# Causal masking of the row-maximum pass in the softmax attention phase moved from TensorE to VectorE, with the VectorE batch loop written out

A Trainium2 kernel in raw Bass, reviewed for correctness before it was run.

## The reference

~~~python
import numpy as np
import jax
import jax.numpy as jnp
def _softmax(x, axis=-1):
    return jax.nn.softmax(x, axis=axis)
def _gelu(x):
    return jax.nn.gelu(x, approximate=True)
def _silu(x):
    return jax.nn.silu(x)
def _sigmoid(x):
    return jax.nn.sigmoid(x)
def _layernorm(x, axis=-1, eps=1e-05):
    m = jnp.mean(x, axis=axis, keepdims=True)
    v = jnp.var(x, axis=axis, keepdims=True)
    return (x - m) / jnp.sqrt(v + eps)
def _scatter_add(tgt, idx, src, axis=0):
    return tgt.at[idx].add(src)
def _segment_sum(src, seg, n):
    return jax.ops.segment_sum(src, seg, n)
kernel_name = 'mk_decoder_postln_d1_seqx_r4_4b5d56'
def setup_inputs(seed: int=0):
    np.random.seed(seed)
    _w = jnp.asarray
    def _rec_inputs():
        import jax
        import jax.numpy as jnp
        _rk = jax.random.key(seed)
        x = 7.22e-05 + 1 * jax.random.normal(jax.random.fold_in(_rk, 1), (4, 1024, 256), jnp.float32)
        _lenS = 1024 - jax.random.randint(jax.random.fold_in(_rk, 7), (4,), 0, max(1, 1024 // 4) + 1, jnp.int32)
        _lenS2 = 154 - jax.random.randint(jax.random.fold_in(_rk, 8), (4,), 0, max(1, 154 // 4) + 1, jnp.int32)
        _ctx_1024P = jax.random.normal(jax.random.fold_in(_rk, 11), (4, 16, 256), jnp.float32)
        _ctx_1024c = jax.random.dirichlet(jax.random.fold_in(_rk, 511), 0.3 * jnp.ones((16,), jnp.float32), (4, 154))
        _ctx_1024t = jnp.einsum('bsk,bkd->bsd', _ctx_1024c, _ctx_1024P)
        _ctx_1024t = _ctx_1024t * jax.lax.rsqrt(jnp.mean(jnp.square(_ctx_1024t)) + 1e-12) * 0.953939
        ctx_1024 = 0.000227908 + 0.99994 * (_ctx_1024t + 0.3 * jax.random.normal(jax.random.fold_in(_rk, 611), (4, 154, 256), jnp.float32))
        return (x, ctx_1024)
    x, ctx_1024 = _rec_inputs()
    def _L0_attn_setup():
        import jax, jax.numpy as jnp
        import numpy as np
        import math
        N_HEAD = 16
        EPS = 1e-06
        def _phi(x, omega):
            m = omega.shape[1]
            proj = jnp.einsum('bhtd,dm->bhtm', x, omega)
            norm_sq_half = 0.5 * jnp.sum(x * x, axis=-1, keepdims=True)
            return jnp.exp(proj - norm_sq_half) / math.sqrt(m)
        key = jax.random.key(seed)
        ks = jax.random.split(key, 4)
        B, T, C = (2, 256, 256)
        d_h, m = (C // N_HEAD, 128)
        x = jax.random.normal(ks[0], (B, T, C), dtype=jnp.float32)
        W_attn = jax.random.normal(ks[1], (C, 3 * C), dtype=jnp.float32) * (1.0 / math.sqrt(C))
        b_attn = jnp.zeros((3 * C,), dtype=jnp.float32)
        W_proj = jax.random.normal(ks[2], (C, C), dtype=jnp.float32) * (1.0 / math.sqrt(C))
        b_proj = jnp.zeros((C,), dtype=jnp.float32)
        omega = jax.random.normal(ks[3], (d_h, m), dtype=jnp.float32)
        return {'x': x, 'W_attn': W_attn, 'b_attn': b_attn, 'W_proj': W_proj, 'b_proj': b_proj, 'omega': omega}
    _L0_attn_all = _L0_attn_setup()
    _L0_attn_in = {k: v for k, v in _L0_attn_all.items() if k in ('W_attn', 'b_attn', 'W_proj', 'b_proj', 'omega')}
    del _L0_attn_all
    def _L0_xattn_setup():
        import jax, jax.numpy as jnp
        import numpy as np
        EMBED_DIM = 256
        N_HEAD = 16
        HEAD_DIM = EMBED_DIM // N_HEAD
        key = jax.random.key(seed)
        k1, k2, k3, k4, k5, k6 = jax.random.split(key, 6)
        B, T, MEM = (4, 512, 64)
        x = jax.random.normal(k1, (B, T, EMBED_DIM), dtype=jnp.float32)
        ext_mem = jax.random.normal(k2, (B, MEM, EMBED_DIM), dtype=jnp.float32)
        W_attn = jax.random.normal(k3, (EMBED_DIM, 3 * EMBED_DIM), dtype=jnp.float32) / np.sqrt(EMBED_DIM)
        b_attn = jax.random.normal(k4, (3 * EMBED_DIM,), dtype=jnp.float32) * 0.02
        W_proj = jax.random.normal(k5, (EMBED_DIM, EMBED_DIM), dtype=jnp.float32) / np.sqrt(EMBED_DIM)
        b_proj = jax.random.normal(k6, (EMBED_DIM,), dtype=jnp.float32) * 0.02
        return {'x': x, 'ext_mem': ext_mem, 'W_attn': W_attn, 'b_attn': b_attn, 'W_proj': W_proj, 'b_proj': b_proj}
    _L0_xattn_all = _L0_xattn_setup()
    _L0_xattn_in = {k: v for k, v in _L0_xattn_all.items() if k in ('W_attn', 'b_attn', 'W_proj', 'b_proj')}
    del _L0_xattn_all
    def _L0_ffn_setup():
        import jax, jax.numpy as jnp
        import numpy as np
        B, S, H = (1, 512, 256)
        E, K = (16, 4)
        G, TG = (4, 2)
        I_MOE = 128
        N_SH = 2
        SCALE = 2.5
        def _mlp(x, gw, uw, dw):
            return jax.nn.silu(x @ gw.T) * (x @ uw.T) @ dw.T
        def _route(x2d, router_weight, e_bias):
            T = x2d.shape[0]
            scores = jax.nn.sigmoid(x2d @ router_weight.T)
            sc = scores + e_bias[None, :]
            group_scores = jnp.sum(jax.lax.top_k(sc.reshape(T, G, E // G), 2)[0], axis=-1)
            _, gidx = jax.lax.top_k(group_scores, TG)
            gmask = jnp.zeros((T, G), sc.dtype).at[jnp.arange(T)[:, None], gidx].set(1.0)
            smask = jnp.repeat(gmask, E // G, axis=1)
            masked = jnp.where(smask > 0, sc, 0.0)
            _, tidx = jax.lax.top_k(masked, K)
            tw = jnp.take_along_axis(scores, tidx, axis=1)
            tw = tw / (jnp.sum(tw, axis=-1, keepdims=True) + 1e-20)
            tw = tw * SCALE
            return (tidx, tw)
        def _moe_forward(hidden_states, router_weight, e_bias, gate_w, up_w, down_w, sh_gate_w, sh_up_w, sh_down_w):
            orig_shape = hidden_states.shape
            x = hidden_states.reshape(-1, H)
            T = x.shape[0]
            tidx, tw = _route(x, router_weight, e_bias)
            g = jnp.einsum('th,eih->tei', x, gate_w)
            u = jnp.einsum('th,eih->tei', x, up_w)
            h = jax.nn.silu(g) * u
            yo = jnp.einsum('tei,ehi->teh', h, down_w)
            combine = jnp.zeros((T, E), tw.dtype).at[jnp.arange(T)[:, None], tidx].add(tw)
            routed = jnp.einsum('te,teh->th', combine, yo)
            shared = _mlp(hidden_states.reshape(-1, H), sh_gate_w, sh_up_w, sh_down_w)
            return (routed + shared).reshape(orig_shape)
        key = jax.random.key(seed)
        ks = jax.random.split(key, 9)
        s = 0.02
        return {'hidden_states': jax.random.normal(ks[0], (B, S, H), jnp.float32), 'router_weight': jax.random.normal(ks[1], (E, H), jnp.float32) * s, 'e_bias': jnp.zeros((E,), jnp.float32), 'gate_w': jax.random.normal(ks[2], (E, I_MOE, H), jnp.float32) * s, 'up_w': jax.random.normal(ks[3], (E, I_MOE, H), jnp.float32) * s, 'down_w': jax.random.normal(ks[4], (E, H, I_MOE), jnp.float32) * s, 'sh_gate_w': jax.random.normal(ks[5], (N_SH * I_MOE, H), jnp.float32) * s, 'sh_up_w': jax.random.normal(ks[6], (N_SH * I_MOE, H), jnp.float32) * s, 'sh_down_w': jax.random.normal(ks[7], (H, N_SH * I_MOE), jnp.float32) * s}
    _L0_ffn_all = _L0_ffn_setup()
    _L0_ffn_in = {k: v for k, v in _L0_ffn_all.items() if k in ('router_weight', 'e_bias', 'gate_w', 'up_w', 'down_w', 'sh_gate_w', 'sh_up_w', 'sh_down_w')}
    del _L0_ffn_all
    return {'x': x, 'ctx_1024': ctx_1024, 'L0_attn_W_attn': _L0_attn_in['W_attn'], 'L0_attn_b_attn': _L0_attn_in['b_attn'], 'L0_attn_W_proj': _L0_attn_in['W_proj'], 'L0_attn_b_proj': _L0_attn_in['b_proj'], 'L0_attn_omega': _L0_attn_in['omega'], 'L0_xattn_W_attn': _L0_xattn_in['W_attn'], 'L0_xattn_b_attn': _L0_xattn_in['b_attn'], 'L0_xattn_W_proj': _L0_xattn_in['W_proj'], 'L0_xattn_b_proj': _L0_xattn_in['b_proj'], 'L0_ffn_router_weight': _L0_ffn_in['router_weight'], 'L0_ffn_e_bias': _L0_ffn_in['e_bias'], 'L0_ffn_gate_w': _L0_ffn_in['gate_w'], 'L0_ffn_up_w': _L0_ffn_in['up_w'], 'L0_ffn_down_w': _L0_ffn_in['down_w'], 'L0_ffn_sh_gate_w': _L0_ffn_in['sh_gate_w'], 'L0_ffn_sh_up_w': _L0_ffn_in['sh_up_w'], 'L0_ffn_sh_down_w': _L0_ffn_in['sh_down_w']}
def reference(x, ctx_1024, L0_attn_W_attn, L0_attn_b_attn, L0_attn_W_proj, L0_attn_b_proj, L0_attn_omega, L0_xattn_W_attn, L0_xattn_b_attn, L0_xattn_W_proj, L0_xattn_b_proj, L0_ffn_router_weight, L0_ffn_e_bias, L0_ffn_gate_w, L0_ffn_up_w, L0_ffn_down_w, L0_ffn_sh_gate_w, L0_ffn_sh_up_w, L0_ffn_sh_down_w):
    import jax
    import jax.numpy as jnp
    def _L0_attn_ref(x, W_attn, b_attn, W_proj, b_proj, omega):
        import jax, jax.numpy as jnp
        import numpy as np
        import math
        N_HEAD = 16
        EPS = 1e-06
        def _phi(x, omega):
            m = omega.shape[1]
            proj = jnp.einsum('bhtd,dm->bhtm', x, omega)
            norm_sq_half = 0.5 * jnp.sum(x * x, axis=-1, keepdims=True)
            return jnp.exp(proj - norm_sq_half) / math.sqrt(m)
        B, T, C = x.shape
        nh = N_HEAD
        d_h = C // nh
        qkv = x @ W_attn + b_attn
        q, k, v = jnp.split(qkv, 3, axis=-1)
        q = q.reshape(B, T, nh, d_h).transpose(0, 2, 1, 3)
        k = k.reshape(B, T, nh, d_h).transpose(0, 2, 1, 3)
        v = v.reshape(B, T, nh, d_h).transpose(0, 2, 1, 3)
        scale = 1.0 / math.sqrt(d_h)
        q = q * scale
        k = k * scale
        phi_q = _phi(q, omega)
        phi_k = _phi(k, omega)
        kv = phi_k[..., :, None] * v[..., None, :]
        S = jnp.cumsum(kv, axis=2)
        Z = jnp.cumsum(phi_k, axis=2)
        num = jnp.einsum('bhtm,bhtmd->bhtd', phi_q, S)
        den = jnp.einsum('bhtm,bhtm->bht', phi_q, Z)[..., None] + EPS
        y = num / den
        y = y.transpose(0, 2, 1, 3).reshape(B, T, C)
        return y @ W_proj + b_proj
    def _L0_xattn_ref(x, ext_mem, W_attn, b_attn, W_proj, b_proj):
        import jax, jax.numpy as jnp
        import numpy as np
        EMBED_DIM = 256
        N_HEAD = 16
        HEAD_DIM = EMBED_DIM // N_HEAD
        B, T, C = x.shape
        qkv = x @ W_attn + b_attn
        q, k, v = jnp.split(qkv, 3, axis=2)
        to_heads = lambda t: t.reshape(B, -1, N_HEAD, HEAD_DIM).transpose(0, 2, 1, 3)
        q, k, v = (to_heads(q), to_heads(k), to_heads(v))
        mem_k = to_heads(ext_mem)
        k = jnp.concatenate([mem_k, k], axis=2)
        v = jnp.concatenate([mem_k, v], axis=2)
        mem_len = k.shape[2] - T
        att = jnp.einsum('bhtd,bhsd->bhts', q, k) * (1.0 / np.sqrt(HEAD_DIM))
        causal = jnp.tril(jnp.ones((T, T), dtype=bool))
        full_mask = jnp.concatenate([jnp.ones((T, mem_len), dtype=bool), causal], axis=1)
        att = jnp.where(full_mask[None, None], att, -jnp.inf)
        att = jax.nn.softmax(att, axis=-1)
        y = jnp.einsum('bhts,bhsd->bhtd', att, v)
        y = y.transpose(0, 2, 1, 3).reshape(B, T, C)
        return y @ W_proj + b_proj
    def _L0_ffn_ref(hidden_states, router_weight, e_bias, gate_w, up_w, down_w, sh_gate_w, sh_up_w, sh_down_w):
        import jax, jax.numpy as jnp
        import numpy as np
        B, S, H = (1, 512, 256)
        E, K = (16, 4)
        G, TG = (4, 2)
        I_MOE = 128
        N_SH = 2
        SCALE = 2.5
        def _mlp(x, gw, uw, dw):
            return jax.nn.silu(x @ gw.T) * (x @ uw.T) @ dw.T
        def _route(x2d, router_weight, e_bias):
            T = x2d.shape[0]
            scores = jax.nn.sigmoid(x2d @ router_weight.T)
            sc = scores + e_bias[None, :]
            group_scores = jnp.sum(jax.lax.top_k(sc.reshape(T, G, E // G), 2)[0], axis=-1)
            _, gidx = jax.lax.top_k(group_scores, TG)
            gmask = jnp.zeros((T, G), sc.dtype).at[jnp.arange(T)[:, None], gidx].set(1.0)
            smask = jnp.repeat(gmask, E // G, axis=1)
            masked = jnp.where(smask > 0, sc, 0.0)
            _, tidx = jax.lax.top_k(masked, K)
            tw = jnp.take_along_axis(scores, tidx, axis=1)
            tw = tw / (jnp.sum(tw, axis=-1, keepdims=True) + 1e-20)
            tw = tw * SCALE
            return (tidx, tw)
        def _moe_forward(hidden_states, router_weight, e_bias, gate_w, up_w, down_w, sh_gate_w, sh_up_w, sh_down_w):
            orig_shape = hidden_states.shape
            x = hidden_states.reshape(-1, H)
            T = x.shape[0]
            tidx, tw = _route(x, router_weight, e_bias)
            g = jnp.einsum('th,eih->tei', x, gate_w)
            u = jnp.einsum('th,eih->tei', x, up_w)
            h = jax.nn.silu(g) * u
            yo = jnp.einsum('tei,ehi->teh', h, down_w)
            combine = jnp.zeros((T, E), tw.dtype).at[jnp.arange(T)[:, None], tidx].add(tw)
            routed = jnp.einsum('te,teh->th', combine, yo)
            shared = _mlp(hidden_states.reshape(-1, H), sh_gate_w, sh_up_w, sh_down_w)
            return (routed + shared).reshape(orig_shape)
        return _moe_forward(hidden_states, router_weight, e_bias, gate_w, up_w, down_w, sh_gate_w, sh_up_w, sh_down_w)
    x = _layernorm(x + _L0_attn_ref(x, L0_attn_W_attn, L0_attn_b_attn, L0_attn_W_proj, L0_attn_b_proj, L0_attn_omega), axis=-1)
    x = _layernorm(x + _L0_xattn_ref(x, ctx_1024, L0_xattn_W_attn, L0_xattn_b_attn, L0_xattn_W_proj, L0_xattn_b_proj), axis=-1)
    x = _layernorm(x + _L0_ffn_ref(x, L0_ffn_router_weight, L0_ffn_e_bias, L0_ffn_gate_w, L0_ffn_up_w, L0_ffn_down_w, L0_ffn_sh_gate_w, L0_ffn_sh_up_w, L0_ffn_sh_down_w), axis=-1)
    return x
_drawn_inputs = setup_inputs
def setup_inputs(seed=0):
    import zlib
    import numpy as np
    out = dict(_drawn_inputs(seed))
    spreads = {'L0_attn_b_attn': (0.0, 0.1), 'L0_attn_b_proj': (0.0, 0.1), 'L0_ffn_e_bias': (0.0, 0.489)}
    factors = {'L0_attn_omega': 2.992,
     'L0_xattn_b_attn': 3.822,
     'L0_xattn_b_proj': 2.794,
     'L0_ffn_router_weight': 8.0,
     'L0_ffn_gate_w': 3.823,
     'L0_ffn_up_w': 3.754,
     'L0_ffn_down_w': 3.775,
     'L0_ffn_sh_gate_w': 3.394,
     'L0_ffn_sh_up_w': 3.361,
     'L0_ffn_sh_down_w': 3.374}
    for name, (base, spread) in spreads.items():
        noise = np.random.default_rng([zlib.crc32(name.encode()), seed]).standard_normal(out[name].shape)
        drawn = base * np.exp(spread * noise) if base else spread * noise
        out[name] = jnp.asarray(drawn.astype(out[name].dtype))
    for name, factor in factors.items():
        out[name] = (out[name] * factor).astype(out[name].dtype)
    return out
~~~

## The kernel before

This version passed the check below.

Parts that the change does not touch are left out, as marked.

~~~python
from contextlib import ExitStack
import concourse.bass as bass
from concourse import mybir
F32 = mybir.dt.float32
BF16 = mybir.dt.bfloat16
F32R = mybir.dt.float32r
ALU = mybir.AluOpType
ACT = mybir.ActivationFunctionType
AX = mybir.AxisListType
B, T, C = 4, 1024, 256
HEADS, HD = 16, 16
FEAT = 128
MEM = 154
EXPERTS, SHARED, INNER = 16, 2, 128
ALL_EXPERTS = EXPERTS + SHARED
TOPK, GROUPS, TOP_GROUPS, ROUTE_SCALE = 4, 4, 2, 2.5
LN_EPS = 1e-5
DEN_EPS = 1e-6
P = 128
TILE = 512
HALVES = T // TILE
CT = C // P
TB = TILE // P
QUADS = HEADS // 4
NQ = B * QUADS
BLOCKS = T // P
V1 = HD + 1
VW = 4 * V1
PARTS = 3
LEFT = ((0, 3, 0, 1), (3, 2, 1, 1), (5, 1, 2, 1))
RIGHT = ((0, 3, 0, 3), (3, 2, 0, 2), (5, 1, 0, 1))
SIX = 6
STACK = SIX * HD
STACK1 = STACK + PARTS
START = 1
BIG = 3.0e38
MEMR = MEM - P
MEMW = P + 32
class Phase:
# ... lines 40 to 49 left out
    def sb(self, name, shape, dt=F32):
        return self.ctx.enter_context(self.nc.sbuf_tensor(f"{self.name}_{name}", shape, dt))
    def ps(self, name, shape, dt=F32):
        return self.ctx.enter_context(self.nc.psum_tensor(f"{self.name}_{name}", shape, dt))
    def sem(self, name):
        self.held.append(self.nc.alloc_semaphore(f"{self.name}_{name}"))
        return self.held[-1]
    def chain_sem(self):
        self.held.append(self.nc.alloc_semaphore(f"{self.name}_chain"))
# ... lines 59 to 68 left out
class Chain:
    def __init__(self, eng, sem):
        self.eng, self.sem, self.n = eng, sem, 0
    def restart(self):
        self.eng.sem_clear(self.sem)
        self.n = 0
# ... lines 75 to 78 left out
QUAD_ROWS = 4 * HD
def load_stack(eng, dst, parts, quad, order, sem):
    for first, count, part, n in order:
        src = parts[part:part + n, bass.ds(quad * QUAD_ROWS, QUAD_ROWS)].rearrange("r (d h) t -> r d (h t)", d=HD)
        if n < count:
            src = src.broadcast_to([count, *src.shape[1:]])
        eng.dma_start(dst[first * HD:(first + count) * HD].rearrange("p h t -> p (h t)"), src).then_inc(sem, 16)
def three_passes(nc, out, left, right, start, stop):
    nc.tensor.matmul(out, left[0], right[1], start=start, stop=False)
    nc.tensor.matmul(out, left[1], right[0], start=False, stop=False)
    return nc.tensor.matmul(out, left[0], right[0], start=False, stop=stop)
def project(nc, io):
    xT, w_d, bT_d, bv_d, v_out = io["xT1"], io["w1"], io["bT1"], io["bv1"], io["v"]
    out = (io["q_parts"], io["k_parts"])
    NS = 2 * CT
    n_tiles = B * C // P
    with Phase(nc, "pj") as ph:
# ... lines 96 to 140 left out
        def _(sp):
# ... lines 142 to 146 left out
            def batch_row(b):
                for half in range(HALVES):
# ... lines 149 to 153 left out
                    for t in range(TB):
                        rows = v_out.rearrange("(i t) w -> i t w", t=T)[bass.ds(b * QUADS, QUADS),
                                                                        half * TILE + t * P:half * TILE + (t + 1) * P]
                        sp.dma_start(rows.rearrange("g t w -> t g w"),
                                     v[:, half, t].rearrange("p (g h) d -> p g (h d)", g=QUADS)).then_inc(v_out_sem[half], 16)
                    sp.wait_ge(n_split, b * HALVES + half + 1 + START)
                    sp.dma_start(io["norms"][:, bass.ds(b * 2 * HEADS, 2 * HEADS), cols].rearrange("n h t -> h n t"),
# ... lines 161 to 292 left out
def linear_attention(nc, io):
    SLOTS = QUADS
    ROUNDS = NQ // SLOTS
    with Phase(nc, "la") as ph:
# ... lines 297 to 321 left out
        LOADS = 9
        N_CONST = 5
# ... lines 324 to 329 left out
        def _(sp):
            ph.start(sp)
            for first, count, part, n in RIGHT:
                src = io["omega_parts"][part:part + n]
                sp.dma_start(omega[first * HD:(first + count) * HD, :], src).then_inc(consts_in, 16)
            sp.dma_start(cap[:, :, :], io["cap"]).then_inc(consts_in, 16)
            sp.dma_start(ident[:, :], io["ident"]).then_inc(consts_in, 16)
            def load(kk, pr):
                heads = bass.ds(kk * HEADS + pr * 4, 4)
                for side, (dst, stored_parts) in enumerate(((q[pr], io["q_parts"]), (k[pr], io["k_parts"]))):
                    load_stack(sp, dst, stored_parts, kk * SLOTS + pr, LEFT, landed[pr])
                    sp.dma_start(dst[STACK:STACK1], io["norms"].rearrange("n (h s) t -> n h s t", s=2)[:, heads, side]).then_inc(landed[pr], 16)
                sp.dma_start(v[pr][:, :, :], io["v"][bass.ds(kk * (SLOTS * T) + pr * T, T)]
                             .rearrange("(n p) w -> p n w", p=P)).then_inc(landed[pr], 16)
# ... lines 344 to 357 left out
        def _(pe):
            pe.wait_ge(consts_in, 16 * N_CONST + START)
            pe.wait_ge(cleared, 3 + START)
            def features(kk, pr, c):
                if c == 0:
# ... lines 363 to 365 left out
                nc.tensor.matmul(ps_kT[:, :, :], omega[:, :], k[pr][:, :, cols],
                                 start=True, stop=True).then_inc(kT_ps, 1)
                pe.wait_ge(qT_done, step(kk, pr, c) + START)
                nc.tensor.matmul(ps_qT[:, :, :], omega[:, :], q[pr][:, :, cols],
                                 start=True, stop=True).then_inc(qT_ps, 1)
                if c < BLOCKS - 1:
                    pe.wait_ge(k_done, state_step(kk, pr, c) + START)
                    for j in range(4):
                        last = nc.tensor.matmul(ps_k[:, j], k[pr][:, j, cols], omega[:, :], start=True, stop=True)
                    last.then_inc(k_ps, 1)
            def quad(kk, pr, following):
                for c in range(BLOCKS):
                    d = c % 2
# ... lines 379 to 408 left out
                    if c < BLOCKS - 1:
                        pe.wait_ge(stateT_done, state_step(kk, pr, c) + 1 + START)
                        pe.wait_ge(state_done, state_step(kk, pr, c) + START)
                        nc.tensor.transpose(ps_state[:, 0:P], stateT[:, :], ident[:, :]).then_inc(state_ps, 1)
            features(0, 0, 0)
            with pe.Fori(0, ROUNDS - 1) as kk:
# ... lines 415 to 419 left out
        def _(act):
# ... lines 421 to 426 left out
            def exp_k(kk, pr, c):
                act.wait_ge(k_ps, state_step(kk, pr, c) + 1 + START)
                nc.scalar.activation(phi_k[:, c % 2], ps_k[:, :, :], ACT.Exp).then_inc(k_done, 1)
            def quad(kk, pr, following):
                for c in range(BLOCKS - 1):
                    exps(kk, pr, c + 1)
# ... lines 433 to 445 left out
        def _(dve):
            nc.vector.memset(omega[STACK:STACK1, :], 1.0).then_inc(cleared, 1)
            nc.vector.memset(ps_y[:, :], 0.0).then_inc(cleared, 1)
            nc.vector.memset(ps_stateT[:, :], 0.0).then_inc(cleared, 1)
            dve.wait_ge(consts_in, 16 * N_CONST + START)
            with dve.Fori(0, ROUNDS) as kk:
# ... lines 452 to 472 left out
def close_attention(nc, io, stage, weights=None):
# ... lines 474 to 476 left out
    AHEAD = 1 if on else 2
    out = (io["q_parts"], io["k_parts"])
    NS = 2 * CT
    with Phase(nc, f"cl{stage}") as ph:
# ... lines 481 to 528 left out
        N_CONST = 6 if on else 4
        LOADS = 5
# ... lines 531 to 556 left out
        def _(sp):
# ... lines 558 to 566 left out
            sp.dma_start(bias[:, :, :], io[f"bo{stage}"]).then_inc(consts_in, 16)
            sp.dma_start(ident[:, :], io["ident"]).then_inc(consts_in, 16)
            if on:
                sp.dma_start(w_qkv[:, :, :], io["w2"].rearrange("(a p) n -> p a n", p=P)).then_inc(consts_in, 16)
# ... lines 571 to 580 left out
            def batch_row(b, more):
                for half in range(HALVES):
# ... lines 583 to 597 left out
                    for t in range(TB):
                        rows = io["v"].rearrange("(i t) w -> i t w", t=T)[bass.ds(b * QUADS, QUADS),
                                                                          half * TILE + t * P:half * TILE + (t + 1) * P]
                        sp.dma_start(rows.rearrange("g t w -> t g w"),
                                     v[:, half, t].rearrange("p (g h) d -> p g (h d)", g=QUADS)).then_inc(v_out[half], 16)
            with sp.Fori(0, B - 1) as b:
                batch_row(b, True)
# ... lines 605 to 616 left out
        def _(pool):
# ... lines 618 to 623 left out
            def inputs(b, half):
# ... lines 625 to 630 left out
                nc.gpsimd.tensor_tensor(yn[:, half], y[:, half], inv[:, half], ALU.mult).then_inc(scaled, 1)
                nc.gpsimd.tensor_tensor(xb[:, half], x[:, half], bias[:, :, :], ALU.add).then_inc(biased, 1)
            def root(b, half):
                pool.wait_ge(var_ready, tile(b, half) + 1 + START)
# ... lines 635 to 648 left out
        def _(pe):
# ... lines 650 to 680 left out
            def turn_scores(b, half):
# ... lines 682 to 686 left out
                last.then_inc(s_ps, 1)
            def row(b, first, more):
                for half in range(HALVES):
                    pe.wait_ge(normed[half], b + 1 + START)
                    pe.wait_ge(t_done, tile(b, half) + START)
                    for a in range(CT):
                        for t in range(TB):
                            last = nc.tensor.transpose(ps_t[:, a, t * P:(t + 1) * P], xn[:, half, t, a * P:(a + 1) * P], ident[:, :])
                    last.then_inc(t_ps, 1)
                    if not on and not (first and half == 0):
                        turn_scores(*((b, 0) if half else (b - 1, 1)))
                    row_ahead, half_ahead = (half + AHEAD) // HALVES, (half + AHEAD) % HALVES
# ... lines 699 to 704 left out
            for half in range(AHEAD):
                out_project(0, half)
            row(0, True, True)
            with pe.Fori(1, B - 1) as b:
                row(b, False, True)
            row(B - 1, False, False)
            if not on:
                turn_scores(B - 1, 1)
        @blk.scalar
        def _(act):
# ... lines 715 to 719 left out
            if not on:
                act.wait_ge(cleared, 1 + START)
            def store_scores(b, half):
                n = tile(b, half)
# ... lines 724 to 727 left out
                act.dma_start(io["score"][bass.ds(b * T + half * TILE, TILE)].rearrange("(n p) e -> p n e", p=P),
                              score[:, half]).then_inc(scores_out[half], 16)
            def row(b, first, more):
                for half in range(HALVES):
                    n = tile(b, half)
# ... lines 733 to 738 left out
                    if not on:
                        if not (first and half == 0):
                            store_scores(*((b, 0) if half else (b - 1, 1)))
                        act.wait_ge(r_ps, n + 1 + START)
                        nc.scalar.activation(scoreT[0:32, :], ps_r[:, :], ACT.Sigmoid).then_inc(r_done, 1)
                    if on:
                        for s in range(NS):
# ... lines 746 to 750 left out
                            nc.scalar.activation(full[:, s], ps_qk[:, s % 2], ACT.Identity,
                                                 bias=bias_qk[:, s:s + 1]).then_inc(qk_full[s % 2], 1)
            row(0, True, True)
            with act.Fori(1, B - 1) as b:
                row(b, False, True)
            row(B - 1, False, False)
            if not on:
                store_scores(B - 1, 1)
        @blk.vector
        def _(dve):
# ... lines 761 to 763 left out
            else:
                nc.vector.memset(scoreT[:, :], 0.0).then_inc(cleared, 1)
            dve.wait_ge(first_in, 16 * CT + START)
            if eps:
                chain.link(nc.vector.tensor_scalar(inv[:, 0], inv[:, 0], eps, None, ALU.add))
            nc.vector.reciprocal(inv[:, 0], inv[:, 0]).then_inc(first_inv, 1)
            dve.wait_ge(den_in, 16 + START)
            if eps:
                chain.link(nc.vector.tensor_scalar(den[:, :], den[:, :], eps, None, ALU.add))
            nc.vector.reciprocal(den[:, :], den[:, :]).then_inc(den_inv, 1)
            dve.wait_ge(consts_in, 16 * N_CONST + START)
            def sum_up(b, half):
# ... lines 776 to 779 left out
                for t in range(0, TB, 2):
                    ins = nc.vector.tensor_tensor(z[:, t:t + 2], ps_o[:, half % AHEAD, t:t + 2], xb[:, half, t:t + 2], ALU.add)
                ins.then_inc(summed, 1)
                dve.wait_ge(summed, n + 1 + START)
# ... lines 784 to 803 left out
            def copy_v(b, half):
                dve.wait_ge(v_ps, tile(b, half) + 1 + START)
                dve.wait_ge(v_out[half], b * (16 * TB) + START)
                for t in range(TB):
                    last = nc.vector.tensor_tensor(v[:, half, t, :, 0:HD],
                                                   ps_v[:, t].rearrange("p (h d) -> p h d", d=HD),
                                                   bias_v[:, :].rearrange("p (h d) -> p h d", d=HD), ALU.add)
                last.then_inc(v_full, 1)
            def row(b, more):
                chain.restart()
                for half in range(HALVES):
                    following = (b, 1) if half == 0 else (b + 1, 0) if more else None
# ... lines 816 to 825 left out
            normalise(0, 0)
            with dve.Fori(0, B - 1) as b:
                row(b, True)
            row(B - 1, False)
KEY_BLOCKS = TILE // P
def score_groups():
    groups, unit = [], 0
    for half in range(HALVES):
# ... lines 834 to 837 left out
        for blk in range((half + 1) * KEY_BLOCKS):
            groups.append((half, "causal", blk, max(0, blk - half * KEY_BLOCKS) * P, [unit, unit + 1]))
            unit += 2
    return groups, unit
GROUPS_OF_QUAD, UNITS = score_groups()
DIAGONALS = 2 * BLOCKS
BANK = 512
MAX_PIECES = [(j, t, n, n * BANK, min(MEM + (t + 1) * P, (n + 1) * BANK))
              for t in range(BLOCKS) for j in range(4) for n in range(-(-(MEM + (t + 1) * P) // BANK))]
PIECES = len(MAX_PIECES)
PIECE_SLOTS = 3
MAX_BANKS = 3
START_PIECES = 4
TURN_BANK = START_PIECES % MAX_BANKS
def piece_banks():
    places, used = [], [0] * MAX_BANKS
    for m in range(PIECES):
        bank = (m + (m >= START_PIECES)) % MAX_BANKS
        places.append((bank, used[bank]))
        used[bank] += 1
    return places, used
PIECE_BANK, BANK_USES = piece_banks()
AFTER_TURN = [m for m in range(START_PIECES, PIECES) if PIECE_BANK[m][0] == TURN_BANK][0]
def pieces_between(lead):
    steps = []
    for half, kind, kb, first, units in GROUPS_OF_QUAD:
        steps += [2 * (TILE - first)] * len(units) + [4 * (TILE - first) if kind != "rest" else 2 * TILE]
    reduction = [64 + hi - lo for _, _, _, lo, hi in MAX_PIECES]
    order = [reduction[(lead + i) % PIECES] for i in range(PIECES)]
    through, at, done, total = [], 0, 0, sum(order)
    for n, cost in enumerate(steps):
        at += cost
        while done < PIECES and sum(order[:done + 1]) <= total * at / sum(steps):
            done += 1
        through.append(done)
    through[-1] = PIECES
    return through
LAG = 2
PROB_SLOTS = 2 * (LAG + 1)
def prob_slot(g, u):
    return (g * UNITS + u) % PROB_SLOTS
def softmax_attention(nc, io, weights):
    SLOTS = QUADS
    with Phase(nc, "sa") as ph:
        ident = ph.sb("ident", [P, P])
        eye = ph.sb("eye", [P, P], BF16)
        later_f = ph.sb("later_f", [P, P])
        later = ph.sb("later", [P, P], BF16)
        q = [ph.sb(f"q{i}", [STACK1, 4, T], BF16) for i in range(SLOTS)]
        k = [ph.sb(f"k{i}", [STACK1, 4, T], BF16) for i in range(SLOTS)]
        km = [ph.sb(f"km{i}", [STACK1, 4, MEMW], BF16) for i in range(SLOTS)]
        v = [ph.sb(f"v{i}", [P, BLOCKS, VW]) for i in range(SLOTS)]
        vm = [ph.sb(f"vm{i}", [P, VW + P]) for i in range(SLOTS)]
        prob = ph.sb("prob", [P, PROB_SLOTS, 2, TILE])
        y = ph.sb("y", [P, 2, T])
        piece_max = ph.sb("piece_max", [P, 4, BLOCKS, PIECE_SLOTS])
        neg_max = ph.sb("neg_max", [P, 4 * BLOCKS])
        max_rest = ph.sb("max_rest", [4 * BLOCKS, P])
        max_parts = ph.sb("max_parts", [4 * BLOCKS, 2, PARTS, P], BF16)
        ps_s = ph.ps("ps_s", [P, 2, 2, TILE])
        ps_m = ph.ps("ps_m", [P, MAX_BANKS, BANK])
        ps_y = ph.ps("ps_y", [P, TILE])
        turned = ps_m[0:4 * BLOCKS, TURN_BANK, 0:P]
        consts_in, cleared, chain_sem = ph.sem("consts_in"), ph.sem("cleared"), ph.chain_sem()
        landed, max_in, stored = ph.sems("landed", SLOTS), ph.sems("max_in", SLOTS), ph.sems("stored", 2)
        scored = ph.sem("scored")
        expd = ph.sems("expd", 2)
        masked, summed = ph.sem("masked"), ph.sem("summed")
        turn = ph.sem("turn")
        y_done = ph.sem("y_done")
        piece_ps, piece_done = ph.sem("piece_ps"), ph.sems("piece_done", MAX_BANKS)
        max_done, max_ps, max_split = ph.sem("max_done"), ph.sem("max_ps"), ph.sem("max_split")
        LOADS = 11
        LEAD = 14
        def quad_before(b, g):
            return b * QUADS + g
        def after(b, g, n=1):
            nb, ng = b + (g + n) // QUADS, (g + n) % QUADS
            return None if isinstance(nb, int) and nb >= B else (nb, ng)
        blk = ph.block()
        @blk.sync
        def _(sp):
            ph.start(sp)
            for dst, name in ((ident, "ident"), (later_f, "later")):
                sp.dma_start(dst[:, :], io[name]).then_inc(consts_in, 16)
            def load(b, g):
                load_stack(sp, q[g], io["q_parts"], quad_before(b, g), LEFT, landed[g])
                load_stack(sp, k[g], io["k_parts"], quad_before(b, g), RIGHT, landed[g])
                load_stack(sp, km[g], io["mem_parts"], quad_before(b, g), RIGHT, landed[g])
                sp.dma_start(v[g][:, :, :], io["v"][bass.ds(b * (QUADS * T) + g * T, T)]
                             .rearrange("(n p) w -> p n w", p=P)).then_inc(landed[g], 16)
                sp.dma_start(vm[g][:, :], io["mem"][bass.ds(b * (QUADS * P) + g * P, P)]).then_inc(landed[g], 16)
            def maxima(b, g):
                sp.wait_ge(max_split, quad_before(b, g) + 1 + START)
                for part in range(PARTS):
                    sp.dma_start(q[g][STACK + part:STACK + part + 1].rearrange("a h t -> a (h t)"),
                                 max_parts[:, g % 2, part]).then_inc(max_in[g], 16)
            def batch_row(b, last):
                for g in range(QUADS):
                    if not (last and g == QUADS - 1):
                        maxima(*after(b, g))
                    if last:
                        for e in range(g * W_SLOTS // QUADS, (g + 1) * W_SLOTS // QUADS):
                            weights.load(sp, io, e)
                    sp.wait_ge(y_done, (quad_before(b, g) + 1) * HALVES + START)
                    sp.dma_start(io["y"][bass.ds(b * (QUADS * P) + g * P, P)], y[:, g % 2]).then_inc(stored[g % 2], 16)
                    if not last:
                        load(b + 1, g)
            for g in range(QUADS):
                sp.wait_ge(cleared, g + 1 + (g > 0) + START)
                load(0, g)
            maxima(0, 0)
            with sp.Fori(0, B - 1) as b:
                batch_row(b, False)
            batch_row(B - 1, True)
            for pr in range(2):
                sp.wait_ge(stored[pr], NQ // 2 * 16 + START)
        @blk.tensor
        def _(pe):
            pe.wait_ge(consts_in, 32 + START)
            pe.wait_ge(cleared, 2 + START)
            def piece(b, g, m):
                j, t, _, lo, hi = MAX_PIECES[m]
                s, before = PIECE_BANK[m]
                if m == 0:
                    pe.wait_ge(landed[g], b * (16 * LOADS) + 16 * LOADS + START)
                qs = q[g][0:STACK, j, t * P:(t + 1) * P]
                pe.wait_ge(piece_done[s], quad_before(b, g) * BANK_USES[s] + before + START)
                if m == AFTER_TURN:
                    pe.wait_ge(max_split, quad_before(b, g) + START)
                if lo == 0:
                    nc.tensor.matmul(ps_m[:, s, 0:MEM], qs, km[g][0:STACK, j, 0:MEM], start=True, stop=True, skip_group_check=True)
                a = max(lo, MEM)
                last = nc.tensor.matmul(ps_m[:, s, a - lo:hi - lo], qs, k[g][0:STACK, j, a - MEM:hi - MEM],
                                        start=lo > 0, stop=True, skip_group_check=True)
                a, e = max(lo, MEM + t * P), hi
                if a < e:
                    first = MEM + t * P
                    last = nc.tensor.matmul(ps_m[:, s, a - lo:e - lo], eye[:, :], later[:, a - first:e - first],
                                            start=False, stop=True, skip_group_check=True)
                last.then_inc(piece_ps, 1)
            def turn_maxima(b, g):
                pe.wait_ge(max_done, quad_before(b, g) + 1 + START)
                if after(b, g) is not None:
                    pe.wait_ge(piece_done[TURN_BANK], (quad_before(b, g) + 1) * BANK_USES[TURN_BANK]
                               + PIECE_BANK[AFTER_TURN][1] + START)
                nc.tensor.transpose(turned, neg_max[:, :], ident[:, :]).then_inc(max_ps, 1)
            def scores(b, g, group, u):
                half, kind, kb, first, units = group
                s = u % 2
                pe.wait_ge(expd[s], quad_before(b, g) * (UNITS // 2) + u // 2 + START)
                queries = slice(half * TILE + first, (half + 1) * TILE)
                if kind == "rest":
                    for j in range(4):
                        last = nc.tensor.matmul(ps_s[32 * j:32 * j + 32, s, 0], km[g][:, j, P:MEMW], q[g][:, j, queries],
                                                start=True, stop=True)
                else:
                    for jj in range(2):
                        j = 2 * (u - units[0]) + jj
                        keys = km[g][:, j, 0:P] if kind == "memory" else k[g][:, j, kb * P:(kb + 1) * P]
                        last = nc.tensor.matmul(ps_s[:, s, jj, 0:TILE - first], keys, q[g][:, j, queries], start=True, stop=True)
                last.then_inc(scored, 1)
            def sums(b, g, group, n_masked, finish):
                half, kind, kb, first, units = group
                for u in units:
                    pe.wait_ge(expd[u % 2], quad_before(b, g) * (UNITS // 2) + u // 2 + 1 + START)
                if n_masked:
                    pe.wait_ge(masked, quad_before(b, g) * DIAGONALS + n_masked + START)
                if kind == "rest":
                    pe.wait_ge(y_done, quad_before(b, g) * HALVES + half + START)
                    last = nc.tensor.matmul(ps_y[:, :], vm[g][:, VW:VW + P], prob[:, prob_slot(g, units[0]), 0],
                                            start=True, stop=True, skip_group_check=True)
                else:
                    for j in range(4):
                        values = vm[g][:, j * V1:(j + 1) * V1] if kind == "memory" else v[g][:, kb, j * V1:(j + 1) * V1]
                        last = nc.tensor.matmul(ps_y[32 * j:32 * j + V1, first:TILE], values,
                                                prob[:, prob_slot(g, units[j // 2]), j % 2, 0:TILE - first],
                                                start=False, stop=True, skip_group_check=True)
                if finish:
                    last.then_inc(summed, 1)
            def batch_row(b):
# ... lines 1019 to 1028 left out
                def next_sums(g, step):
                    sums(b, *waiting.pop(0))
                    pieces(g, step)
                for g in range(QUADS):
                    pe.wait_ge(max_in[g], b * (16 * PARTS) + 16 * PARTS + START)
                    step, n_masked = 0, 0
# ... lines 1035 to 1046 left out
                while waiting:
                    next_sums(QUADS - 1, step - 1)
            through = pieces_between(LEAD)
            for m in range(PIECES + LEAD):
                if m == PIECES + START_PIECES:
                    turn_maxima(0, 0)
                piece(0, m // PIECES, m % PIECES)
            with pe.Fori(0, B - 1) as b:
                batch_row(b)
            batch_row(B - 1)
        @blk.scalar
        def _(act):
            def copy_half(b, g, half):
                act.wait_ge(summed, quad_before(b, g) * HALVES + half + 1 + START)
                act.wait_ge(stored[g % 2], b * (QUADS // 2 * 16) + g // 2 * 16 + START)
                nc.scalar.activation(y[:, g % 2, half * TILE:(half + 1) * TILE], ps_y[:, :], ACT.Copy).then_inc(y_done, 1)
            with act.Fori(0, B) as b:
                for g in range(QUADS):
                    for half, kind, kb, first, units in GROUPS_OF_QUAD:
                        for u in units:
                            s, slot = u % 2, prob_slot(g, u)
                            act.wait_ge(scored, quad_before(b, g) * UNITS + u + 1 + START)
                            if kind == "rest":
                                src, dst = ps_s[:, s, 0], prob[:, slot, 0]
                            else:
                                src, dst = ps_s[:, s, :, 0:TILE - first], prob[:, slot, :, 0:TILE - first]
                            nc.scalar.activation(dst, src, ACT.Exp, scale=HD ** -0.5).then_inc(expd[s], 1)
                        if kind == "memory" and half == 1:
                            copy_half(b, g, 0)
                        if kind == "memory" and half == 0 and g > 0:
                            copy_half(b, g - 1, 1)
                copy_half(b, QUADS - 1, 1)
        @blk.gpsimd
        def _(pool):
            with pool.Fori(0, B) as b:
                for g in range(QUADS):
                    for half, kind, kb, first, units in GROUPS_OF_QUAD:
                        if kind == "causal" and kb >= half * KEY_BLOCKS:
                            for u in units:
                                pool.wait_ge(expd[u % 2], quad_before(b, g) * (UNITS // 2) + u // 2 + 1 + START)
                                pool.sem_inc(turn, 1)
                                square = prob[:, prob_slot(g, u), :, 0:P]
                                nc.gpsimd.affine_select(out=square, in_=square, compare_op=ALU.is_ge, fill=0.0, base=0,
                                                        pattern=[[0, 2], [1, P]], channel_multiplier=-1).then_inc(masked, 1)
        @blk.vector
        def _(dve):
            chain = Chain(dve, chain_sem)
            chain.link(nc.vector.memset(piece_max[:, :, :, :], -BIG))
            nc.vector.memset(ps_y[:, :], 0.0)
            for i in range(SLOTS):
                chain.link(nc.vector.memset(km[i][STACK:STACK1, :, :], 0.0))
                nc.vector.memset(km[i][STACK:STACK1, :, 0:MEM], 1.0)
                nc.vector.memset(k[i][STACK:STACK1, :, :], 1.0).then_inc(cleared, 1)
                if i == 0:
                    dve.wait_ge(consts_in, 32 + START)
                    nc.vector.tensor_copy(eye[:, :], ident[:, :])
                    nc.vector.tensor_copy(later[:, :], later_f[:, :]).then_inc(cleared, 1)
            FIRST_PIECES = START_PIECES + 1
            def reduce_pieces(b, g, first, end):
                for m in range(first, end):
                    j, t, n, lo, hi = MAX_PIECES[m]
                    dve.wait_ge(piece_ps, quad_before(b, g) * PIECES + m + 1 + START)
                    s = PIECE_BANK[m][0]
                    nc.vector.tensor_reduce(piece_max[:, j, t, n:n + 1], ps_m[:, s, 0:hi - lo], AX.X, ALU.max).then_inc(piece_done[s], 1)
            def quad(b, g):
                reduce_pieces(b, g, FIRST_PIECES, PIECES)
                for s in range(MAX_BANKS):
                    dve.wait_ge(piece_done[s], (quad_before(b, g) + 1) * BANK_USES[s] + START)
                nc.vector.tensor_reduce(neg_max[:, :], piece_max[:, :, :, :].rearrange("p h t n -> p (h t) n"),
                                        AX.X, ALU.max, negate=True).then_inc(max_done, 1)
                if after(b, g) is not None:
                    dve.wait_ge(max_done, quad_before(b, g) + 1 + START)
                    reduce_pieces(*after(b, g), 0, FIRST_PIECES)
                dve.wait_ge(max_ps, quad_before(b, g) + 1 + START)
                if g < 2:
                    dve.wait_ge(max_in[g + 2], b * (16 * PARTS) + START)
                else:
                    dve.wait_ge(max_in[g - 2], b * (16 * PARTS) + 16 * PARTS + START)
                to = max_parts[:, g % 2]
                chain.link(nc.vector.tensor_copy(to[:, 0], turned))
                chain.link(nc.vector.tensor_tensor(max_rest[:, :], turned, to[:, 0], ALU.subtract))
                chain.link(nc.vector.tensor_copy(to[:, 1], max_rest[:, :]))
                nc.vector.tensor_tensor(to[:, 2], max_rest[:, :], to[:, 1], ALU.subtract).then_inc(max_split, 1)
            reduce_pieces(0, 0, 0, FIRST_PIECES)
            with dve.Fori(0, B - 1) as b:
                chain.restart()
                for g in range(QUADS):
                    quad(b, g)
            chain.restart()
            for g in range(QUADS):
                quad(B - 1, g)
EXPERT_W = 2 * C + C
UP, DOWN = C, 2 * C
NT = B * HALVES
ALLB = NT * TB
STEPS = NT * ALL_EXPERTS
SUMS = EXPERTS + 1
FIRST_BLOCKS = TB
W_SLOTS = 6
class Weights:
    def __init__(self, nc, ph):
        self.nc = nc
        self.raw = ph.sb("raw", [P, W_SLOTS, EXPERT_W])
        self.w_in = ph.sems("w_in", ALL_EXPERTS)
        self.hi_done, self.split = ph.sem("hi_done"), ph.sem("split")
    def add_parts(self, ph):
        self.hi, self.lo = ph.sb("hi", [P, ALL_EXPERTS, EXPERT_W], F32R), ph.sb("lo", [P, ALL_EXPERTS, EXPERT_W], F32R)
    def load(self, eng, io, e):
        if e >= 2 * W_SLOTS:
            eng.wait_ge(self.split, e - W_SLOTS + 1)
        eng.dma_start(self.raw[:, e % W_SLOTS], io["experts"][:, e]).then_inc(self.w_in[e], 16)
    def round_up(self, act, e):
        act.wait_ge(self.w_in[e], 16)
        self.nc.scalar.activation(self.hi[:, e], self.raw[:, e % W_SLOTS], ACT.Copy).then_inc(self.hi_done, 1)
    def remainder(self, pool, e):
        pool.wait_ge(self.hi_done, e + 1)
        self.nc.gpsimd.tensor_tensor(self.lo[:, e], self.raw[:, e % W_SLOTS], self.hi[:, e].bitcast(F32), ALU.subtract).then_inc(self.split, 1)
def experts(nc, io, weights):
    w_hi, w_lo = weights.hi, weights.lo
    H_SLOTS = 3
    ROUTE_FIRST_OPS, ROUTE_OPS = 4, 2
    with Phase(nc, "mo") as ph:
        e_bias = ph.sb("e_bias", [P, ALLB, EXPERTS])
        xT = ph.sb("xT", [P, HALVES, CT, TILE])
# ... lines 1171 to 1195 left out
        def down_of(k):
            n, e = divmod(k, ALL_EXPERTS)
            return n * SUMS + max(0, e - 1) + 1
        @blk.sync
        def _(sp):
# ... lines 1201 to 1228 left out
        def _(pe):
            def gate_up(k):
# ... lines 1231 to 1236 left out
                if k >= 2:
                    pe.wait_ge(multiplied, k - 1)
                for first, ps, ready in ((0, ps_g, g_ps), (UP, ps_u, u_ps)):
                    for a in range(CT):
                        cols = slice(first + a * INNER, first + (a + 1) * INNER)
                        last = three_passes(nc, ps[:, s], (w_hi[:, e, cols], w_lo[:, e, cols]), (x_hi[:, n % 2, a], x_lo[:, n % 2, a]),
                                            start=a == 0, stop=a == CT - 1)
# ... lines 1244 to 1308 left out
        def _(dve):
            chain = Chain(dve, chain_sem)
            tt, ts = nc.vector.tensor_tensor, nc.vector.tensor_scalar
            link = chain.link
            def route(lo, hi):
                n = hi - lo
                at = slice(lo, hi)
                link(tt(biased[:, at], score[:, at], e_bias[:, at], ALU.add))
                yield
                four = biased[:, at].rearrange("p n (g a b) -> p n g a b", g=GROUPS, a=2)
                tt(pair_hi[:, at], four[:, :, :, :, 0], four[:, :, :, :, 1], ALU.max)
                yield
                link(tt(pair_lo[:, at], four[:, :, :, :, 0], four[:, :, :, :, 1], ALU.min))
                yield
                tt(g1[:, at], pair_hi[:, at, :, 0], pair_hi[:, at, :, 1], ALU.max)
                yield
                tt(g2[:, at], pair_hi[:, at, :, 0], pair_hi[:, at, :, 1], ALU.min)
                yield
                link(tt(g3[:, at], pair_lo[:, at, :, 0], pair_lo[:, at, :, 1], ALU.max))
                yield
                link(tt(g2[:, at], g2[:, at], g3[:, at], ALU.max))
# ... lines 1330 to 1456 left out
SCRATCH = {
# ... lines 1458 to 1462 left out
def decoder_layer(nc, io):
    for name, (shape, dt) in SCRATCH.items():
        if name not in io:
            io[name] = nc.dram_tensor(f"s_{name}", shape, dt).ap()
# ... lines 1467 to 1531 left out
def kernel(**inputs):
# ... lines 1533 to 1537 left out
    io = {n: nc.dram_tensor(n, a.shape, mybir.dt.from_np(a.dtype), kind="ExternalInput").ap() for n, a in arrays.items()}
    io["out"] = nc.dram_tensor("out", (B * T, C), F32, kind="ExternalOutput").ap()
# ... lines 1540 to 1543 left out
~~~

## The change

Each piece of scores used for the row maxima that reaches the diagonal previously got its causal mask from an extra bf16 identity matmul that accumulated into the PSUM bank. The new version drops that matmul. VectorE instead adds the mask and takes the maximum in one `tensor_tensor_reduce`, reading a window of an fp32 `later` table whose first 512 columns are zero and whose last 128 hold the triangle. The VectorE loop over batches becomes a Python loop, so its semaphore thresholds are constants.

~~~diff
--- before.py
+++ after.py
@@ -879,11 +879,9 @@
 def softmax_attention(nc, io, weights):
     SLOTS = QUADS
     with Phase(nc, "sa") as ph:
         ident = ph.sb("ident", [P, P])
-        eye = ph.sb("eye", [P, P], BF16)
-        later_f = ph.sb("later_f", [P, P])
-        later = ph.sb("later", [P, P], BF16)
+        later = ph.sb("later", [P, BANK + P])
         q = [ph.sb(f"q{i}", [STACK1, 4, T], BF16) for i in range(SLOTS)]
         k = [ph.sb(f"k{i}", [STACK1, 4, T], BF16) for i in range(SLOTS)]
         km = [ph.sb(f"km{i}", [STACK1, 4, MEMW], BF16) for i in range(SLOTS)]
         v = [ph.sb(f"v{i}", [P, BLOCKS, VW]) for i in range(SLOTS)]
@@ -917,10 +915,10 @@
         blk = ph.block()
         @blk.sync
         def _(sp):
             ph.start(sp)
-            for dst, name in ((ident, "ident"), (later_f, "later")):
-                sp.dma_start(dst[:, :], io[name]).then_inc(consts_in, 16)
+            sp.dma_start(ident[:, :], io["ident"]).then_inc(consts_in, 16)
+            sp.dma_start(later[:, BANK:BANK + P], io["later"]).then_inc(consts_in, 16)
             def load(b, g):
                 load_stack(sp, q[g], io["q_parts"], quad_before(b, g), LEFT, landed[g])
                 load_stack(sp, k[g], io["k_parts"], quad_before(b, g), RIGHT, landed[g])
                 load_stack(sp, km[g], io["mem_parts"], quad_before(b, g), RIGHT, landed[g])
@@ -969,13 +967,8 @@
                     nc.tensor.matmul(ps_m[:, s, 0:MEM], qs, km[g][0:STACK, j, 0:MEM], start=True, stop=True, skip_group_check=True)
                 a = max(lo, MEM)
                 last = nc.tensor.matmul(ps_m[:, s, a - lo:hi - lo], qs, k[g][0:STACK, j, a - MEM:hi - MEM],
                                         start=lo > 0, stop=True, skip_group_check=True)
-                a, e = max(lo, MEM + t * P), hi
-                if a < e:
-                    first = MEM + t * P
-                    last = nc.tensor.matmul(ps_m[:, s, a - lo:e - lo], eye[:, :], later[:, a - first:e - first],
-                                            start=False, stop=True, skip_group_check=True)
                 last.then_inc(piece_ps, 1)
             def turn_maxima(b, g):
                 pe.wait_ge(max_done, quad_before(b, g) + 1 + START)
                 if after(b, g) is not None:
@@ -1098,16 +1091,21 @@
                 nc.vector.memset(km[i][STACK:STACK1, :, 0:MEM], 1.0)
                 nc.vector.memset(k[i][STACK:STACK1, :, :], 1.0).then_inc(cleared, 1)
                 if i == 0:
                     dve.wait_ge(consts_in, 32 + START)
-                    nc.vector.tensor_copy(eye[:, :], ident[:, :])
-                    nc.vector.tensor_copy(later[:, :], later_f[:, :]).then_inc(cleared, 1)
+                    chain.link(nc.vector.memset(later[:, 0:BANK], 0.0))
+                    dve.sem_inc(cleared, 1)
             FIRST_PIECES = START_PIECES + 1
             def reduce_pieces(b, g, first, end):
                 for m in range(first, end):
                     j, t, n, lo, hi = MAX_PIECES[m]
                     dve.wait_ge(piece_ps, quad_before(b, g) * PIECES + m + 1 + START)
                     s = PIECE_BANK[m][0]
+                    first = MEM + t * P
+                    if first < hi:
+                        nc.vector.tensor_tensor_reduce(ps_m[:, s, 0:hi - lo], ps_m[:, s, 0:hi - lo], later[:, BANK + lo - first:BANK + hi - first],
+                                                       1.0, -BIG, ALU.add, ALU.max, piece_max[:, j, t, n:n + 1]).then_inc(piece_done[s], 1)
+                        continue
                     nc.vector.tensor_reduce(piece_max[:, j, t, n:n + 1], ps_m[:, s, 0:hi - lo], AX.X, ALU.max).then_inc(piece_done[s], 1)
             def quad(b, g):
                 reduce_pieces(b, g, FIRST_PIECES, PIECES)
                 for s in range(MAX_BANKS):
@@ -1127,15 +1125,12 @@
                 chain.link(nc.vector.tensor_tensor(max_rest[:, :], turned, to[:, 0], ALU.subtract))
                 chain.link(nc.vector.tensor_copy(to[:, 1], max_rest[:, :]))
                 nc.vector.tensor_tensor(to[:, 2], max_rest[:, :], to[:, 1], ALU.subtract).then_inc(max_split, 1)
             reduce_pieces(0, 0, 0, FIRST_PIECES)
-            with dve.Fori(0, B - 1) as b:
+            for b in range(B):
                 chain.restart()
                 for g in range(QUADS):
                     quad(b, g)
-            chain.restart()
-            for g in range(QUADS):
-                quad(B - 1, g)
 EXPERT_W = 2 * C + C
 UP, DOWN = C, 2 * C
 NT = B * HALVES
 ALLB = NT * TB
~~~

## The check

The check is the build for the chip, then a run in the instruction-level simulator with its race detector on. The run must end, and the outputs must be finite and agree with the reference within bounds. The ways it can end:

A. it passes
B. a data race: two accesses to the same memory (SBUF, PSUM or DRAM) that nothing orders, a PSUM bank conflict among them
C. a semaphore race: a wait that different increments can meet, or an increment or clear that is not ordered with a wait and can change what the wait sees
D. deadlock or hang: instructions wait on each other for ever, whether the build finds the cycle, the simulator stops, or the run times out
E. NaN or inf turns up in an output or on the way
F. wrong values: finite, but they differ from the reference by more than the check allows
G. a read of memory that was never written or still holds another tile's data, or an access out of bounds
H. the build refuses the kernel: no space, an operand or instruction that the hardware rules do not allow, or a check of the builder such as low-precision accumulation
I. the chip stops the program with an error

## The review, before the run

**Mask window.** This is the first index to break if the arithmetic is wrong. For a piece `[lo, hi)` with `first = MEM + t * P`, the slice is `later[:, BANK + lo - first:BANK + hi - first]`.
- The branch needs `first < hi <= lo + BANK`, so the start is above 0. Since `hi - first <= P`, the end is at most 640, the table's width.
- t=0: lo=0, hi=282, first=154 gives 358:640, which is 154 zeros and then 128 triangle columns.
- t=2, n=0: lo=0, hi=512, first=410 gives 102:614. For n=1, lo=512 and hi=538 give 614:640. The two halves of the split diagonal meet exactly.
- Lengths equal `hi - lo`. The condition selects the same pieces as the old `a < e`.
- Reassigning `first` inside `reduce_pieces` is harmless, because `range(first, end)` is already evaluated.

**Orientation and values.** The old term was `eye.T @ later = later[query, key]`, and the new one adds the same table with queries on partitions. The mask must be finite, or the old identity matmul would have produced NaN. A fully masked row in a split piece yields a huge negative maximum, which another piece of that row overrides. Adding 0 elsewhere is exact.

**PSUM banks.** VectorE now writes `ps_m[:, s]` as well as reading it.
- `.then_inc(piece_done[s], 1)` sits on that same instruction, and PE waits on `piece_done[s]` before refilling the bank.
- Each piece increments once, because `continue` skips the plain reduce, so `BANK_USES` still holds.
- The transpose into `turned` follows either its `piece_done[TURN_BANK]` wait or, for the last quad, `max_done`. VectorE issues that reduction only after waiting on all three banks.
- VectorE writes do not alter the written-bits (the Trainium skill, "PSUM — Partial Sum Buffer"). The next piece starts with `start=True`, so leftover masked scores are overwritten.
- Only one input is in PSUM and the output is fp32, as the hardware requires.

**PE piece.** `last` is now the key matmul, and it always exists: hi is at least 282 for n=0, and lo is at least 512 afterwards. `piece_ps` still rises once per piece.

**`later` initialisation.** The DMA fills columns 512:640 and the memset fills 0:512, so they are disjoint. `consts_in` still totals 32. VectorE waits for it, and `chain.link` waits for the memset, before any reduction reads the table.

**`cleared`.** The second count is now `dve.sem_inc(cleared, 1)`, a sequencer increment. It follows the chain wait on a memset that completes after `k[0]`'s memset and after `ps_y`'s memset. Values 1 and 2 therefore keep their order, and PE's `2 + START` still covers `ps_y`. SP's thresholds 1, 3, 4, 5 are unchanged.

**`piece_max`.** It is memset under `chain.link`, written per piece, and read after the `piece_done` waits. It is rewritten only after the `max_done` wait.

**Unrolled loop.** `after(3, 3)` gives `None` with integer `b`, so no fifth batch is touched. `chain.restart()` runs once per batch, after every link has been waited for. Thresholds are absolute and match PE's register loop. Constants near 1025 were already used by the old tail.

**Space.** The phase uses about 121 KB of SBUF per partition, plus 18 KB for `raw`, against about 208 KB usable. The `later` change costs 1.5 KB net. PSUM stays at 4+3+1 banks.

**Deadlock.** PE and VectorE consume pieces in the same order as before, and no new cross wait appears.

**Least trusted.** The positional call `tensor_tensor_reduce(..., 1.0, -BIG, ALU.add, ALU.max, piece_max[...])` deserves the least trust. The argument order, `-BIG` as the seed of the maximum, and whether the build accepts add/max with a PSUM input and output cannot be confirmed from other lines shown. A refusal is the likeliest failure; a different meaning of the scalar would give wrong maxima.

Chances: A 75, B 3, C 2, D 2, E 2, F 4, G 1, H 10, I 1.

Forecast: A

## The result

The version passed the check. It also gave the right result on a Trainium2 chip.

## An earlier try

An earlier version of this change failed with a data race:

~~~text
RaceCondition: Single-core race (core 0)
WRITE(sa_shifted) without proper synchronization with prior op WRITE(sa_shifted) which is DVE instruction #923, but this WRITE is only synchronized with DVE instructions through #920.
Prior Instruction I-10264 : DVE TENSOR_TENSOR_REDUCE_ADD_MAX wait:S[sa_piece_ps]>=2 out=[dt.float32@sa_shifted_set:[[1024, 128], [1, 282]], dt.float32@sa_piece_max_set:[[96, 128], [1, 1]]] in=[dt.float32@sa_ps_m_set:[[1536, 128], [1, 282]], dt.float32@sa_later_set+358:[[640, 128], [1, 282]], -300000000000000000000000000000000000000, 1] isa_opcode=174 verify=True op_name=TENSOR_TENSOR_REDUCE_ADD_MAX rd1_en=True subdim=0 shape=CustomDveShape.TTSS imm2=0.0 row=1 perf_max=0 stateful=False 
[cut]
~~~

From that version to this one:

~~~diff
--- before.py
+++ after.py
@@ -875,19 +875,18 @@
 LAG = 2
 PROB_SLOTS = 2 * (LAG + 1)
 def prob_slot(g, u):
     return (g * UNITS + u) % PROB_SLOTS
 def softmax_attention(nc, io, weights):
     SLOTS = QUADS
     with Phase(nc, "sa") as ph:
         ident = ph.sb("ident", [P, P])
         later = ph.sb("later", [P, BANK + P])
-        shifted = ph.sb("shifted", [P, 2, BANK])
         q = [ph.sb(f"q{i}", [STACK1, 4, T], BF16) for i in range(SLOTS)]
         k = [ph.sb(f"k{i}", [STACK1, 4, T], BF16) for i in range(SLOTS)]
         km = [ph.sb(f"km{i}", [STACK1, 4, MEMW], BF16) for i in range(SLOTS)]
         v = [ph.sb(f"v{i}", [P, BLOCKS, VW]) for i in range(SLOTS)]
         vm = [ph.sb(f"vm{i}", [P, VW + P]) for i in range(SLOTS)]
         prob = ph.sb("prob", [P, PROB_SLOTS, 2, TILE])
         y = ph.sb("y", [P, 2, T])
         piece_max = ph.sb("piece_max", [P, 4, BLOCKS, PIECE_SLOTS])
         neg_max = ph.sb("neg_max", [P, 4 * BLOCKS])
@@ -1097,19 +1096,19 @@
                     dve.sem_inc(cleared, 1)
             FIRST_PIECES = START_PIECES + 1
             def reduce_pieces(b, g, first, end):
                 for m in range(first, end):
                     j, t, n, lo, hi = MAX_PIECES[m]
                     dve.wait_ge(piece_ps, quad_before(b, g) * PIECES + m + 1 + START)
                     s = PIECE_BANK[m][0]
                     first = MEM + t * P
                     if first < hi:
-                        nc.vector.tensor_tensor_reduce(shifted[:, m % 2, 0:hi - lo], ps_m[:, s, 0:hi - lo], later[:, BANK + lo - first:BANK + hi - first],
+                        nc.vector.tensor_tensor_reduce(ps_m[:, s, 0:hi - lo], ps_m[:, s, 0:hi - lo], later[:, BANK + lo - first:BANK + hi - first],
                                                        1.0, -BIG, ALU.add, ALU.max, piece_max[:, j, t, n:n + 1]).then_inc(piece_done[s], 1)
                         continue
                     nc.vector.tensor_reduce(piece_max[:, j, t, n:n + 1], ps_m[:, s, 0:hi - lo], AX.X, ALU.max).then_inc(piece_done[s], 1)
             def quad(b, g):
                 reduce_pieces(b, g, FIRST_PIECES, PIECES)
                 for s in range(MAX_BANKS):
                     dve.wait_ge(piece_done[s], (quad_before(b, g) + 1) * BANK_USES[s] + START)
                 nc.vector.tensor_reduce(neg_max[:, :], piece_max[:, :, :, :].rearrange("p h t n -> p (h t) n"),
                                         AX.X, ALU.max, negate=True).then_inc(max_done, 1)
@@ -1121,25 +1120,22 @@
                     dve.wait_ge(max_in[g + 2], b * (16 * PARTS) + START)
                 else:
                     dve.wait_ge(max_in[g - 2], b * (16 * PARTS) + 16 * PARTS + START)
                 to = max_parts[:, g % 2]
                 chain.link(nc.vector.tensor_copy(to[:, 0], turned))
                 chain.link(nc.vector.tensor_tensor(max_rest[:, :], turned, to[:, 0], ALU.subtract))
                 chain.link(nc.vector.tensor_copy(to[:, 1], max_rest[:, :]))
                 nc.vector.tensor_tensor(to[:, 2], max_rest[:, :], to[:, 1], ALU.subtract).then_inc(max_split, 1)
             reduce_pieces(0, 0, 0, FIRST_PIECES)
-            with dve.Fori(0, B - 1) as b:
+            for b in range(B):
                 chain.restart()
                 for g in range(QUADS):
                     quad(b, g)
-            chain.restart()
-            for g in range(QUADS):
-                quad(B - 1, g)
 EXPERT_W = 2 * C + C
 UP, DOWN = C, 2 * C
 NT = B * HALVES
 ALLB = NT * TB
 STEPS = NT * ALL_EXPERTS
 SUMS = EXPERTS + 1
 FIRST_BLOCKS = TB
 W_SLOTS = 6
 class Weights:
~~~

## Why

The new VectorE write is safe because its output buffer is one that the PE/VectorE handshake already protects. Each masked piece runs `tensor_tensor_reduce(ps_m[:, s, 0:hi - lo], ps_m[:, s, 0:hi - lo], later[...], ...)`, so the element-wise result goes back into the bank it was read from.

Two writes to one bank are ordered through PE. Pieces 0 and 3 of a quad both use bank 0. In the first quad, the reduction of piece 0 raises `piece_done[0]`. PE's piece 3 waits for it in `pe.wait_ge(piece_done[s], quad_before(b, g) * BANK_USES[s] + before + START)` with `before` equal to 1. PE then raises `piece_ps`, and VectorE's piece 3 waits for `m + 1 + START`, which is 5. VectorE's second write therefore follows its first.

The earlier try shows the small slip that breaks this. It wrote the sums to `shifted[:, m % 2, 0:hi - lo]`, a scratch of two slots, and the detector reported two writes to `sa_shifted` with no ordering. The prior write waits for `S[sa_piece_ps]>=2` and reads `sa_later_set+358`, which is piece 0 of the first quad. In code order the next writer of slot 0 is piece 2. It uses bank 2, whose first use waits for no earlier reduction, and VectorE waits only on `piece_ps` in between. Three banks rotated under PE's control, but two slots rotated under nothing. The later instruction is cut from the message, so naming piece 2 rests on the code.

`piece_max` is a second output, but each piece has its own cell `[:, j, t, n:n + 1]`. The cells are rewritten only after `dve.wait_ge(max_done, quad_before(b, g) + 1 + START)`.

The masked scores left in the bank do not leak. For `lo == 0` the key matmul has `start=False`, so it overwrites only because the `start=True` memory matmul before it cleared the written-bits of the whole bank, and VectorE writes do not set them (the Trainium skill, "PSUM — Partial Sum Buffer"). Without that clearing, old masked scores would be added in.

The turn bank also holds. Where a next quad exists, the transpose waits for that quad's piece 1 to be reduced; in the last quad it waits for `max_done`, which follows every reduction. `AFTER_TURN` is piece 6, the next piece in that bank, and it waits for `max_split`, which follows every read of `turned`.

The mask window stays inside the 640 columns. The lowest start is 102, for t=2, n=0 and t=6, n=1, and every piece that reaches the end of its row ends at 640. The `lo - first` in the start puts the triangle on the right keys.

The message for the earlier try also shows how the call lowers: `TENSOR_TENSOR_REDUCE_ADD_MAX`, scalars -3e38 and 1, and `sa_piece_max` as second output. That supports the positional arguments, and the pass shows that a PSUM output is accepted.

The evidence does not settle why the batch loop was written out. No run of the in-place write with `dve.Fori` kept is shown. Pieces 0 and 2 both lie in `reduce_pieces(0, 0, 0, FIRST_PIECES)`, before that loop, so unrolling alone would not order them. The body of `Chain.link` is left out, so the order of `dve.sem_inc(cleared, 1)` behind the memset rests on the pass.

## On a chip

The check counts a PSUM bank conflict as a data race, and the pass reported none between VectorE's new write and PE's refill. On silicon such a meeting can raise an error, return wrong data or drop a write, and the hardware does not stall to prevent it (the Trainium skill, "PSUM — Partial Sum Buffer"). The `piece_done` and `piece_ps` waits in the code keep the two apart, and the version gave the right result on a Trainium2 chip.

## The review in hindsight

The forecast was right. The step that decided it is "`.then_inc(piece_done[s], 1)` sits on that same instruction, and PE waits on `piece_done[s]` before refilling the bank", together with "`continue` skips the plain reduce, so `BANK_USES` still holds".

That step gives only half of the order. The earlier try failed on two VectorE writes to one buffer, and the review does not ask what separates two such writes to one PSUM bank, though it does ask this for `piece_max`. The answer is the rest of the chain: PE's refill raises `piece_ps`, and VectorE waits for it before its next write to that bank.

"The next piece starts with `start=True`" is true but short. For `lo == 0` the key columns are written with `start=False` and depend on the memory matmul clearing the whole bank.

The call named as least trusted, at 10 for a refusal, turned out sound. The earlier try's message prints the lowered operation with both scalars and both outputs. The window numbers also agree with it: the review's 358 is the offset printed there.

## What to carry to other kernels

When an instruction gains an element-wise output that nobody needs, give that output a buffer whose reuse is already guarded. Here writing in place into the PSUM bank passed, while a two-slot scratch rotated by `m % 2` raced on writes from the same engine. Program order on one engine did not satisfy the detector, so for each slot follow the chain of semaphores from one write to the next. If the write is in place, check that nothing later needs the old contents. If the in-place target is a PSUM bank, also check that the next matmul group clears the written-bits before any `start=False` write.
